# A change to a kernel

A Trainium2 kernel in raw Bass. Each change is traced through the code before it is run; then its result is given, and at the end why.

## The kernel

This version passes the check below. Parts that the changes do not touch are left out, as marked.

~~~python
from contextlib import ExitStack
import concourse.bass as bass
from concourse import mybir
ALU = mybir.AluOpType
ACT = mybir.ActivationFunctionType
AX = mybir.AxisListType
F32 = mybir.dt.float32
F32R = mybir.dt.float32r
BF16 = mybir.dt.bfloat16
I32 = mybir.dt.int32
P = 128
T = 512
# ... lines 13 to 15 left out
BETA_EPS = 1e-6
MASKED = -1e30
def raw(ap):
    return ap.bitcast(F32)
def two_block_kernel(nc, x_in, W_in, conv_w, conv_b, W_g, b_g, forget_base, W_out,
# ... lines 21 to 23 left out
    N, _, D = x_in.shape
    HR = W_out.shape[1]
    C2 = HR // 2
    TAPS = conv_w.shape[2]
# ... lines 28 to 30 left out
    NQ, _, DH = Wq.shape
    K0, K1 = 4, 2
    NB = N * J
    SCALE = float(D) ** -0.5
    assert D == P and I0 == 2 * P and I1 == 2 * P and T == x_in.shape[1]
    root = ExitStack()
    scope = [root]
    def sb(name, shape, dt=F32):
        return scope[-1].enter_context(nc.sbuf_tensor(name, shape, dt))
    def ps(name, shape, dt=F32):
        return scope[-1].enter_context(nc.psum_tensor(name, shape, dt))
    def sem(name):
# ... lines 43 to 48 stand in the diff
        return nc.tensor.matmul(dst, w_lo, m_hi, start=False, stop=stop)
    with root:
        xres = sb("xres", [P, NB, D])
        x_hi = sb("x_hi", [P, N * T], F32R)
        x_lo = sb("x_lo", [P, N * T], F32R)
        yT = sb("yT", [P, N * T])
        gT = sb("gT", [P, N * T], F32R)
        ident = sb("ident", [P, P])
        sel = sb("sel", [P, E0, P], F32R)
        s_const0 = sem("const_zeroed")
# ... lines 59 to 62 left out
        with scope[-1], nc.Block() as block:
            @block.sync
            def _(sp):
                for n in range(N):
                    sp.dma_start(xres[:, n * J:(n + 1) * J, :],
                                 x_in[n].rearrange("(j p) d -> p j d", p=P)).then_inc(s_xload, 16)
                sp.wait_ge(s_xload, 16 * N)
# ... lines 70 to 84 left out
        def norm_and_route(tag, E, K, router_load, router_transposed, bias_load):
            scope.append(ExitStack())
            with scope[-1]:
# ... lines 88 to 90 left out
                xn = sb(tag + "xn", [P, 2, J, D])
# ... lines 92 to 121 left out
                s_hi = sem(tag + "x_hi_ready")
# ... lines 123 to 129 left out
                with nc.Block() as block:
# ... lines 131 to 141 left out
                    def _(dve):
# ... lines 143 to 148 left out
                        nc.vector.tensor_scalar(rstd[:], mv[:, :, 1], LN_EPS, None, ALU.add).then_inc(s_var, 1)
# ... lines 150 to 159 left out
                        nc.vector.tensor_tensor(rw_lo[:, 0:E], rw[:, 0:E], raw(rw_hi[:, 0:E]),
                                                ALU.subtract).then_inc(s_rwh, 1)
# ... lines 162 to 164 left out
                        for n in range(N):
                            if n >= 2:
                                dve.wait_ge(s_tr, n - 1)
                            for j in range(J):
                                k = n * J + j
                                nc.vector.tensor_scalar(xn[:, n % 2, j, :], xres[:, k, :], mv[:, k, 0:1],
                                                        rstd[:, k:k + 1], ALU.subtract,
                                                        ALU.mult).then_inc(s_xn, 1)
                            if n >= 1:
                                dve.wait_ge(s_hi, n)
                                nc.vector.tensor_tensor(x_lo[:, (n - 1) * T:n * T], p_x[:, (n - 1) % 2, :],
                                                        raw(x_hi[:, (n - 1) * T:n * T]),
                                                        ALU.subtract).then_inc(s_lo, 1)
                        dve.wait_ge(s_hi, N)
                        nc.vector.tensor_tensor(x_lo[:, (N - 1) * T:N * T], p_x[:, (N - 1) % 2, :],
                                                raw(x_hi[:, (N - 1) * T:N * T]), ALU.subtract).then_inc(s_lo, 1)
# ... lines 181 to 188 left out
                        if bias_load is not None:
                            dve.wait_ge(s_rb, 16)
                            chain(nc.vector.tensor_tensor(lg[:, :, 0:E], p_lg[:, :, 0:E],
                                                          rb[:, 0:E].unsqueeze(1).broadcast_to([P, NB, E]), ALU.add))
# ... lines 193 to 195 left out
                        chain(nc.vector.tensor_tensor(lg[:, :, 0:E], lg[:, :, 0:E], over_experts(mx[:]), ALU.subtract))
                        dve.wait_ge(s_exp, 1)
                        chain(nc.vector.tensor_reduce(out=sm[:], in_=pr[:, :, 0:E], op=ALU.add, axis=AX.X))
                        chain(nc.vector.reciprocal(sm[:], sm[:]))
                        chain(nc.vector.tensor_tensor(pr[:, :, 0:E], pr[:, :, 0:E], over_experts(sm[:]), ALU.mult))
# ... lines 201 to 212 left out
                        chain(nc.vector.tensor_tensor(pr[:, :, 0:E], pr[:, :, 0:E], cut[:, :, 0:E], ALU.mult))
                        chain(nc.vector.tensor_reduce(out=sm[:], in_=pr[:, :, 0:E], op=ALU.add, axis=AX.X))
                        chain(nc.vector.reciprocal(sm[:], sm[:]))
                        chain(nc.vector.tensor_tensor(pr[:, :, 0:E], pr[:, :, 0:E], over_experts(sm[:]), ALU.mult))
                        chain(nc.vector.memset(c2[:], 0.0))
                        chain(nc.vector.tensor_copy(c_hi[:, :, 0:E], pr[:, :, 0:E]))
                        chain(nc.vector.tensor_copy(c2[:, :, 0:E], raw(c_hi[:, :, 0:E])))
                        nc.vector.tensor_tensor(c2[:, :, 16:16 + E], pr[:, :, 0:E], raw(c_hi[:, :, 0:E]),
                                                ALU.subtract).then_inc(s_c2, 1)
                    @block.scalar
                    def _(act):
                        act.wait_ge(s_var, 1)
                        nc.scalar.activation(rstd[:], rstd[:], ACT.Sqrt).then_inc(s_std, 1)
                        for n in range(N):
                            act.wait_ge(s_tr, n + 1)
                            nc.scalar.activation(x_hi[:, n * T:(n + 1) * T], p_x[:, n % 2, :],
                                                 ACT.Copy).then_inc(s_hi, 1)
                        act.wait_ge(s_rt, 3)
                        nc.scalar.activation(pr[:, :, 0:E], lg[:, :, 0:E], ACT.Exp).then_inc(s_exp, 1)
                        for n in range(N):
                            act.wait_ge(s_gt, n + 1)
                            nc.scalar.activation(gT[:, n * T:(n + 1) * T], p_g[:, n % 2, :],
                                                 ACT.Copy).then_inc(s_gc, 1)
                    @block.tensor
                    def _(pe):
# ... lines 238 to 240 left out
                        for n in range(N):
# ... lines 242 to 249 left out
                        for k in range(NB):
                            if k % J == 0:
                                pe.wait_ge(s_lo, k // J + 1)
                            last = mm3(p_lg[:, k, 0:E], x_hi[:, k * P:(k + 1) * P], x_lo[:, k * P:(k + 1) * P],
# ... lines 254 to 256 left out
                        for n in range(N):
# ... lines 258 to 263 left out
            scope.pop()
        norm_and_route("a_", E0, K0, router_w, False,
                       router_b.rearrange("(a e) -> a e", a=1).broadcast_to([P, E0]))
        scope.append(ExitStack())
        with scope[-1]:
            win_raw = sb("win_raw", [C2, 4, D])
            wg_raw = sb("wg_raw", [C2, 4, HR])
            wout_raw = sb("wout_raw", [D, HR])
            win_hi = sb("win_hi", [D, 4, C2], F32R)
# ... lines 273 to 280 stand in the diff
            fb = sb("fb", [C2, 2])
# ... lines 282 to 301 stand in the diff
            p_i = ps("p_i", [P, 2, T])
            s_ld = sem("r_weights_loaded")
            s_wt = sem("r_weights_transposed")
            s_wh = sem("r_weights_high")
            s_wl = sem("r_weights_low")
            s_small = sem("r_small_step")
            s_sp = sem("r_softplus_step")
            pad = TAPS - 1
            with nc.Block() as block:
                @block.sync
                def _(sp):
# ... lines 313 to 316 left out
                    with nc.allow_non_contiguous_dma(reason="a few hundred bias values"):
                        sp.dma_start(cb[:], conv_b.rearrange("(c p) -> p c", p=C2)).then_inc(s_ld, 16)
                        sp.dma_start(bg[:], b_g.rearrange("(c p) -> p c", p=C2)).then_inc(s_ld, 16)
# ... lines 320 to 322 left out
                def _(pe):
                    pe.wait_ge(s_ld, 7 * 16)
                    for c in range(4):
                        last = nc.tensor.transpose(p_gate[:, 0, c * C2:(c + 1) * C2], win_raw[:, c, :],
                                                   ident[0:C2, 0:C2])
                    last.then_inc(s_wt, 1)
                    for hc in range(2):
                        for gc in range(4):
                            last = nc.tensor.transpose(p_f[0:C2, hc, gc * C2:(gc + 1) * C2],
                                                       wg_raw[:, gc, hc * C2:(hc + 1) * C2], ident[0:C2, 0:C2])
                    last.then_inc(s_wt, 1)
                    for hc in range(2):
                        last = nc.tensor.transpose(p_i[0:C2, 0, hc * P:(hc + 1) * P],
                                                   wout_raw[:, hc * C2:(hc + 1) * C2], ident[:])
                    last.then_inc(s_wt, 1)
                splits = [
                    (lambda: win_hi[:].rearrange("p a b -> p (a b)"), lambda: win_lo[:].rearrange("p a b -> p (a b)"),
                     lambda: p_gate[:, 0, 0:4 * C2], 1),
                    (lambda: wg_hi[:, 0:4, :].rearrange("p a b -> p (a b)"), lambda: wg_lo[:, 0:4, :].rearrange("p a b -> p (a b)"),
# ... lines 342 to 349 stand in the diff
                    for hi, lo, src, need in splits:
                        act.wait_ge(s_wt, need)
                        nc.scalar.activation(hi(), src(), ACT.Copy).then_inc(s_wh, 1)
                    act.wait_ge(s_ld, 7 * 16)
                    nc.scalar.activation(spt[:], fb[:], ACT.Abs).then_inc(s_sp, 1)
                    act.wait_ge(s_sp, 1)
                    nc.scalar.activation(spt[:], spt[:], ACT.Exp, scale=-1.0).then_inc(s_sp, 1)
                    act.wait_ge(s_sp, 2)
                    nc.scalar.activation(spt[:], spt[:], ACT.Ln, bias=1.0).then_inc(s_sp, 1)
                @block.vector
                def _(dve):
                    for k, (hi, lo, src, need) in enumerate(splits):
                        dve.wait_ge(s_wh, k + 1)
# ... lines 363 to 369 stand in the diff
                    dve.wait_ge(s_small, 1)
# ... lines 371 to 377 stand in the diff
            s_xl = sem("r_conv_low")
            s_fi = sem("r_gates_projected")
            s_tf = sem("r_forget_tanh")
            s_ti = sem("r_input_tanh")
            s_al = sem("r_alpha")
            s_a2 = sem("r_alpha_squared")
            s_be = sem("r_beta")
            s_gl = sem("r_gelu")
# ... lines 386 to 489 stand in the diff
            s_l = sem(tag + "weights_low")
            return s_h, s_l
# ... lines 492 to 503 stand in the diff
                p_gate = ps(tag + "p_gate", [P, 2, T])
                p_acc = ps(tag + "p_acc", [P, T])
                p_tr = ps(tag + "p_tr", [P, T])
                B = 1 if gated else 2
                s_up = sem(tag + "up_done")
                s_h = sem(tag + "activated")
                s_lin = sem(tag + "linear_gated")
                s_g = sem(tag + "gated")
                s_hi = sem(tag + "gated_high")
                s_lo = sem(tag + "gated_low")
                s_dn = sem(tag + "down_done")
                s_ys = sem(tag + "tile_sum")
                s_tr = sem(tag + "tile_transposed")
                s_xr = sem(tag + "residual_added")
                s_out = sem(tag + "stored")
                def blocks(run):
                    run(0, first=True, last=False)
                    yield 1, N - 1
                    run(N - 1, first=False, last=True)
# ... lines 523 to 529 stand in the diff
                            pe.wait_ge(s_g, q + 1)
                            nc.tensor.matmul(p_gate[:, e % 2, :], sel[:, e, :], gT[:, tile_cols(n)],
                                             start=True, stop=True)
                            pe.wait_ge(s_h, q + 1)
                            for c in range(2):
                                last = mm3(p_up[:, e % B, c, :], up_hi[:, e, c, :], up_lo[:, e, c, :], x_h, x_l)
                            last.then_inc(s_up, 1)
                            if gated:
                                pe.wait_ge(s_g, q + 2)
                                for c in range(2):
                                    last = mm3(p_lin[:, 0, c, :], lin_hi[:, e, c, :], lin_lo[:, e, c, :], x_h, x_l)
                                last.then_inc(s_lin, 1)
                        def down(n, e):
                            pe.wait_ge(s_lo, n * E + e + 3)
                            if e == 0:
                                pe.wait_ge(s_ys, n + 1)
                                for k, b in enumerate((b2_hi, b2_lo)):
# ... lines 547 to 554 stand in the diff
                            pe.wait_ge(s_xr, n + 1)
                            for j in range(J):
                                last = nc.tensor.transpose(p_tr[:, j * P:(j + 1) * P], ys[:, j * P:(j + 1) * P],
                                                           ident[:])
# ... lines 559 to 574 stand in the diff
                        with pe.Fori(1, N - 1) as n:
                            tile(n, False, False)
                        tile(N - 1, False, True)
                    @block.scalar
                    def _(act):
                        act.sem_inc(s_h, B)
                        def activate(n, e):
                            q = n * E + e
                            act.wait_ge(s_up, q + 1)
                            act.wait_ge(s_g, q + 1)
                            for c in range(2):
                                last = nc.scalar.activation(h[:, e % 2, c, :], p_up[:, e % B, c, :], act_fn,
                                                            bias=bias_up[:, e, c:c + 1])
                            last.then_inc(s_h, 1)
                        def high(n, e):
# ... lines 590 to 596 stand in the diff
                            for k in range(1, E + 1):
                                if k < E:
                                    activate(n, k)
                                elif not last:
                                    activate(n + 1, 0)
                                high(n, k - 1)
                        tile(0, True, False)
                        with act.Fori(1, N - 1) as n:
                            tile(n, False, False)
                        tile(N - 1, False, True)
                    @block.vector
                    def _(dve):
                        dve.sem_inc(s_g, 2)
                        dve.sem_inc(s_lo, 2)
                        dve.sem_inc(s_ys, 1)
                        dve.sem_inc(s_xr, 1)
                        def gate(n, e):
                            q = n * E + e
                            dve.wait_ge(s_h, q + B + 1)
                            dve.wait_ge(s_lo, q + 1)
                            if not gated:
                                nc.vector.tensor_tensor(g[:, e % 2, :, :], h[:, e % 2, :, :],
                                                        p_gate[:, e % 2, :].unsqueeze(1).broadcast_to([P, 2, T]),
                                                        ALU.mult).then_inc(s_g, 1)
                            else:
                                nc.vector.tensor_tensor(h[:, e % 2, :, :], h[:, e % 2, :, :],
                                                        p_gate[:, e % 2, :].unsqueeze(1).broadcast_to([P, 2, T]),
                                                        ALU.mult).then_inc(s_hg, 1)
                                dve.wait_ge(s_hg, q + 1)
                                dve.wait_ge(s_lin, q + 1)
                                for c in range(2):
                                    last = nc.vector.scalar_tensor_tensor(
                                        out=g[:, e % 2, c, :], in0=p_lin[:, 0, c, :], scalar=bias_lin[:, e, c:c + 1],
                                        in1=h[:, e % 2, c, :], op0=ALU.add, op1=ALU.mult)
                                last.then_inc(s_g, 1)
                        def low(n, e):
# ... lines 633 to 642 stand in the diff
                            dve.wait_ge(s_tr, n + 1)
                            rows = xres[:, bass.ds(n * J, J), :]
                            nc.vector.tensor_tensor(rows, p_tr[:].rearrange("p (j d) -> p j d", j=J), rows,
                                                    ALU.add).then_inc(s_xr, 1)
                        def tile(n, first, last):
                            if first:
                                gate(n, 0)
                            for k in range(1, E + 1):
                                if k < E:
                                    gate(n, k)
# ... lines 653 to 659 stand in the diff
                            if last:
                                tile_sum(n)
                                residual(n)
                        s_hg = s_halfgated
                        tile(0, True, False)
                        with dve.Fori(1, N - 1) as n:
                            tile(n, False, False)
                        tile(N - 1, False, True)
                    if store:
                        @block.sync
                        def _(sp):
                            with sp.Fori(0, N) as n:
                                sp.wait_ge(s_xr, n + 2)
                                sp.dma_start(out[bass.ds(n, 1)].rearrange("a (j p) d -> p (a j) d", p=P),
                                             xres[:, bass.ds(n * J, J), :]).then_inc(s_out, 16)
                            sp.wait_ge(s_out, 16 * N)
            scope.pop()
        s_halfgated = sem("half_gated")
        def split_parts(parts, s_hi, s_lo, block, before=0, s_before=None):
            @block.scalar
            def _(act):
                if s_before is not None:
                    act.wait_ge(s_before, before)
                for hi, lo, src in parts:
                    nc.scalar.activation(hi, src, ACT.Copy).then_inc(s_hi, 1)
            @block.vector
            def _(dve):
                for k, (hi, lo, src) in enumerate(parts):
                    dve.wait_ge(s_hi, k + 1)
                    nc.vector.tensor_tensor(lo, src, raw(hi), ALU.subtract).then_inc(s_lo, 1)
        scope.append(ExitStack())
        with scope[-1]:
# ... lines 692 to 696 left out
            b2_hi = sb("b2_hi", [P, D], F32R)
            b2_lo = sb("b2_lo", [P, D], F32R)
            scope.append(ExitStack())
            with scope[-1]:
# ... lines 701 to 703 left out
                b2_raw = sb("b2_raw", [P, D])
# ... lines 705 to 710 left out
                with nc.Block() as block:
# ... lines 712 to 728 left out
                    def _(act):
                        act.wait_ge(s_ew, 5 * 16)
                        for hi, lo, src in parts:
                            nc.scalar.activation(hi, src, ACT.Copy).then_inc(s_ewh, 1)
                    @block.vector
                    def _(dve):
                        nc.vector.memset(b2_raw[:], 0.0).then_inc(s_b2z, 1)
                        for k, (hi, lo, src) in enumerate(parts):
                            dve.wait_ge(s_ewh, k + 1)
                            nc.vector.tensor_tensor(lo, src, raw(hi), ALU.subtract).then_inc(s_ewl, 1)
# ... lines 739 to 741 left out
            experts("e0_", E0, w1_hi, w1_lo, b1T, None, None, None, w2_hi, w2_lo, b2_hi, b2_lo, ACT.Gelu, False)
# ... lines 743 to 745 left out
        with scope[-1]:
            wq_raw = sb("wq_raw", [D, NQ, DH])
            wk_raw = sb("wk_raw", [D, DH])
            wv_raw = sb("wv_raw", [D, DH])
            wp_raw = sb("wp_raw", [NQ * DH, D])
            bp_col = sb("bp_col", [D, 1])
            wq_rep = sb("wq_rep", [D, NQ // 2, 2, 4, DH])
            wk_rep = sb("wk_rep", [D, 8, DH])
            wv_rep = sb("wv_rep", [D, 8, DH])
            wq_hi = sb("wq_hi", [D, NQ // 2, P], F32R)
            wq_lo = sb("wq_lo", [D, NQ // 2, P], F32R)
            wk_hi = sb("wk_hi", [D, P], F32R)
            wk_lo = sb("wk_lo", [D, P], F32R)
            wv_hi = sb("wv_hi", [D, P], F32R)
            wv_lo = sb("wv_lo", [D, P], F32R)
            wp_hi = sb("wp_hi", [D, P], F32R)
            wp_lo = sb("wp_lo", [D, P], F32R)
# ... lines 763 to 806 left out
            with nc.Block() as block:
                @block.sync
                def _(sp):
# ... lines 810 to 813 left out
                    with nc.allow_non_contiguous_dma(reason="128 bias values"):
# ... lines 815 to 838 left out
                def _(dve):
                    dve.wait_ge(s_al_, 5 * 16)
                    nc.vector.tensor_copy(wq_rep[:].rearrange("p a b c d -> p (a b) c d"),
                                          wq_raw[:].unsqueeze(2).broadcast_to([D, NQ, 4, DH])).then_inc(s_rep, 1)
                    nc.vector.tensor_copy(wk_rep[:], wk_raw[:].unsqueeze(1).broadcast_to([D, 8, DH])).then_inc(s_rep, 1)
                    nc.vector.tensor_copy(wv_rep[:], wv_raw[:].unsqueeze(1).broadcast_to([D, 8, DH])).then_inc(s_rep, 1)
# ... lines 845 to 850 left out
                    nc.vector.tensor_scalar(q_m[:], bit[:, 0:1], -1.0, None, ALU.mult).then_inc(s_bits, 1)
                    nc.vector.tensor_scalar(k_m[:], bit[:, 1:2], -1.0, None, ALU.mult).then_inc(s_bits, 1)
                    nc.vector.memset(raw(kz[:]), 0.0)
# ... lines 854 to 859 left out
                    for k, (hi, lo, src) in enumerate(wparts):
                        dve.wait_ge(s_th, k + 1)
                        nc.vector.tensor_tensor(lo, src, raw(hi), ALU.subtract).then_inc(s_tl, 1)
                @block.scalar
                def _(act):
                    act.wait_ge(s_rep, 3)
                    act.wait_ge(s_al_, 5 * 16)
                    for hi, lo, src in wparts:
                        nc.scalar.activation(hi, src, ACT.Copy).then_inc(s_th, 1)
# ... lines 869 to 888 left out
            with nc.Block() as block:
                @block.tensor
                def _(pe):
                    with pe.Fori(0, N) as n:
# ... lines 893 to 897 left out
                        for w_hi_, w_lo_ in [(wk_hi[:], wk_lo[:])] + \
                                [(wq_hi[:, g, :], wq_lo[:, g, :]) for g in range(NQ // 2)] + [(wv_hi[:], wv_lo[:])]:
                            claim()
                            mm3(p_a[:], w_hi_, w_lo_, x_h, x_l).then_inc(s_pa, 1)
# ... lines 902 to 948 left out
                        mm3(p_a[:], wp_hi[:], wp_lo[:], at_hi[:], at_lo[:]).then_inc(s_yo, 1)
                @block.scalar
                def _(act):
                    act.sem_inc(s_ex, 1)
                    with act.Fori(0, N) as n:
                        act.wait_ge(s_pa, n * (NQ // 2 + 3) + 1)
                        nc.scalar.activation(ktmp[:], p_a[:], ACT.Copy).then_inc(s_pah, 1)
                        for g in range(NQ // 2):
                            act.wait_ge(s_pa, n * (NQ // 2 + 3) + 2 + g)
                            nc.scalar.activation(qtmp[:], p_a[:], ACT.Copy).then_inc(s_pah, 1)
                        for hd in range(NQ):
# ... lines 960 to 962 left out
                            nc.scalar.activation(ex[:, hd % 2, :], p_st[:, 0:1280], ACT.Exp,
                                                 scale=SCALE).then_inc(s_ex, 1)
                @block.vector
                def _(dve):
                    dve.sem_inc(s_pad, 1)
                    dve.sem_inc(s_mx, 1)
                    dve.sem_inc(s_at, 1)
                    with dve.Fori(0, N) as n:
                        dve.wait_ge(s_pah, n * (NQ // 2 + 1) + 1)
                        for half in range(2):
                            r = slice(64 * half, 64 * half + 64)
                            last = nc.vector.scalar_tensor_tensor(out=kz[r, half, :], in0=raw(ktmp[r, :]), scalar=k_m[r, :],
                                                                  in1=p_a[r, :], op0=ALU.mult, op1=ALU.add)
                        last.then_inc(s_pad, 1)
                        for g in range(NQ // 2):
                            dve.wait_ge(s_pah, n * (NQ // 2 + 1) + 2 + g)
                            nc.vector.scalar_tensor_tensor(out=qs[:, g, :], in0=raw(qtmp[:]), scalar=q_m[:],
                                                           in1=p_a[:], op0=ALU.mult, op1=ALU.add).then_inc(s_pad, 1)
# ... lines 981 to 1000 left out
                        nc.vector.tensor_copy(mx2[:, :, 0:NQ], raw(mx_hi[:])).then_inc(s_m2, 1)
                        nc.vector.tensor_tensor(mx2[:, :, NQ:2 * NQ], mxs[:], raw(mx_hi[:]), ALU.subtract).then_inc(s_m2, 1)
# ... lines 1003 to 1005 left out
                        dve.sem_inc(s_pad, 1)
                        for half in range(2):
# ... lines 1008 to 1012 left out
                            nc.vector.tensor_tensor(at[num, :], p_o[num, :], rd[num, :], ALU.mult).then_inc(s_at, 1)
# ... lines 1014 to 1016 left out
                        nc.vector.tensor_tensor(at_lo[:], at[:], raw(at_hi[:]), ALU.subtract).then_inc(s_all, 1)
                        dve.wait_ge(s_yo, n + 1)
                        nc.vector.tensor_scalar(yT[:, tile_cols(n)], p_a[:], bp_col[:], None,
                                                ALU.add).then_inc(s_pad, 1)
        scope.pop()
        scope.append(ExitStack())
        with scope[-1]:
# ... lines 1024 to 1030 left out
            b2b_hi = sb("b2b_hi", [P, D], F32R)
            b2b_lo = sb("b2b_lo", [P, D], F32R)
            scope.append(ExitStack())
            with scope[-1]:
# ... lines 1035 to 1040 left out
                b2b_raw = sb("b2b_raw", [P, D])
# ... lines 1042 to 1044 left out
                s_z = sem("m_zeroed")
# ... lines 1046 to 1054 left out
                with nc.Block() as block:
# ... lines 1056 to 1060 left out
                    def _(sp):
# ... lines 1062 to 1067 left out
                        sp.wait_ge(s_z, 2)
# ... lines 1069 to 1116 left out
                    def _(act):
                        for s in range(12):
                            act.wait_ge(s_w, s + 1)
                            nc.scalar.activation(target(s)[0], p_w[:, s % 4, :, :], ACT.Copy).then_inc(s_wh, 1)
                        act.wait_ge(s_l, NLD * 16)
                        nc.scalar.activation(b2b_hi[:], b2b_raw[:], ACT.Copy).then_inc(s_wh, 1)
                    @block.vector
                    def _(dve):
                        nc.vector.memset(br[:], 0.0).then_inc(s_z, 1)
                        nc.vector.memset(b2b_raw[:], 0.0).then_inc(s_z, 1)
# ... lines 1127 to 1131 left out
                        for s in range(12):
                            dve.wait_ge(s_wh, s + 1)
                            hi, lo = target(s)
                            nc.vector.tensor_tensor(lo, p_w[:, s % 4, :, :], raw(hi), ALU.subtract).then_inc(s_wl, 1)
                        dve.wait_ge(s_wh, 13)
                        nc.vector.tensor_tensor(b2b_lo[:], b2b_raw[:], raw(b2b_hi[:]), ALU.subtract).then_inc(s_wl, 1)
# ... lines 1138 to 1162 left out
~~~

## The check

Each version is built for the chip and then run in the instruction-level simulator with its race detector on. The run must end, and the outputs must be finite and agree with the reference within bounds. A version can fail by a data race, a semaphore race, a deadlock, NaN or inf, wrong values, a read of memory that it has not written, or a refusal by the build. The simulator fills memory that was never written with NaN and refuses most reads of bytes that still belong to an earlier tile. The race detector takes semaphore waits and drains, with what follows from them, as order. Queue order serves between TensorE's matmuls and transposes, except in the row-tile case below; on another engine it does not order a compute instruction's write after an earlier compute instruction's read, whatever the distance. It also counts as data races, when nothing orders them, two engines on one PSUM bank and 32-partition quadrant, reads included; two matmuls from different row tiles of one tiling mode into one bank and quadrant; and two Pool instructions in which different Q7 cores both read or both write the same 16 partitions, the cores being counted from each operand's start partition. A wait on an engine's compute instruction covers its earlier compute instructions. Most reads of SBUF or PSUM bytes last written under another tensor's name are refused, padding included.

## Change 1, to the kernel above

~~~diff
--- before.py
+++ after.py
@@ -43,6 +43,10 @@
         return root.enter_context(nc.semaphore(name))
     def tile_cols(n):
         return bass.ds(n * T, T)
+    def wait_apart(eng, semaphore, value):
+        eng.wait_ge(semaphore, 1)
+        eng.wait_ge(semaphore, value)
+        eng.wait_ge(semaphore, 1)
     def mm3(dst, w_hi, w_lo, m_hi, m_lo, start=True, stop=True):
         nc.tensor.matmul(dst, w_hi, m_hi, start=start, stop=False)
         nc.tensor.matmul(dst, w_hi, m_lo, start=False, stop=False)
@@ -273,8 +277,7 @@
             win_lo = sb("win_lo", [D, 4, C2], F32R)
             wg_hi = sb("wg_hi", [C2, 8, C2], F32R)
             wg_lo = sb("wg_lo", [C2, 8, C2], F32R)
-            wo_hi = sb("wo_hi", [C2, 2, D], F32R)
-            wo_lo = sb("wo_lo", [C2, 2, D], F32R)
+            wo = sb("wo", [C2, 2, D])
             cw = sb("cw", [C2, 2, TAPS])
             cb = sb("cb", [C2, 2])
             bg = sb("bg", [C2, 4])
@@ -282,20 +285,20 @@
             kf = sb("kf", [C2, 2])
             spt = sb("spt", [C2, 2])
             one_eps = sb("one_eps", [C2, 1])
-            xp = sb("xp", [C2, 2, 4 + T])
-            xb = sb("xb", [C2, 2, 2, T])
+            xp = sb("xp", [C2, 4, 4 + T])
+            cv = sb("cv", [C2, 2, T])
+            xb = sb("xb", [C2, 4, T])
             xb_hi = sb("xb_hi", [C2, 2, T], F32R)
             xb_lo = sb("xb_lo", [C2, 2, T], F32R)
             tf = sb("tf", [C2, 2, T])
-            ti = sb("ti", [C2, 2, T])
-            al = sb("al", [C2, 2, T])
+            ti = sb("ti", [C2, 4, T])
+            al = sb("al", [C2, 4, T])
+            sq = sb("sq", [C2, 2, T])
             be = sb("be", [C2, 2, T])
-            gl = sb("gl", [C2, 2, T])
+            gl = sb("gl", [C2, 4, T])
             xs = sb("xs", [C2, 2, T])
             hs = sb("hs", [C2, 2, T])
             z = sb("z", [C2, 2, T])
-            z_hi = sb("z_hi", [C2, 2, T], F32R)
-            z_lo = sb("z_lo", [C2, 2, T], F32R)
             p_gate = ps("p_gate", [P, 2, T])
             p_xb = ps("p_xb", [P, 2, T])
             p_f = ps("p_f", [P, 2, T])
@@ -342,8 +345,6 @@
                      lambda: p_f[0:C2, 0, 0:4 * C2], 2),
                     (lambda: wg_hi[:, 4:8, :].rearrange("p a b -> p (a b)"), lambda: wg_lo[:, 4:8, :].rearrange("p a b -> p (a b)"),
                      lambda: p_f[0:C2, 1, 0:4 * C2], 2),
-                    (lambda: wo_hi[:].rearrange("p a b -> p (a b)"), lambda: wo_lo[:].rearrange("p a b -> p (a b)"),
-                     lambda: p_i[0:C2, 0, 0:2 * P], 3),
                 ]
                 @block.scalar
                 def _(act):
@@ -363,7 +364,9 @@
                         nc.vector.tensor_tensor(lo(), src(), raw(hi()), ALU.subtract).then_inc(s_wl, 1)
                     dve.wait_ge(s_ld, 7 * 16)
                     nc.vector.memset(xp[:], 0.0)
-                    nc.vector.memset(one_eps[:], 1.0 + BETA_EPS)
+                    nc.vector.memset(one_eps[:], (1.0 + BETA_EPS) / 4)
+                    dve.wait_ge(s_wt, 3)
+                    nc.vector.tensor_copy(wo[:].rearrange("p a b -> p (a b)"), p_i[0:C2, 0, 0:2 * P])
                     nc.vector.tensor_scalar(bg[:], bg[:], 0.5, None, ALU.mult)
                     nc.vector.tensor_scalar(kf[:], fb[:], 0.0, None, ALU.max).then_inc(s_small, 1)
                     dve.wait_ge(s_sp, 3)
@@ -371,7 +374,8 @@
                     nc.vector.tensor_tensor(kf[:], kf[:], spt[:], ALU.add).then_inc(s_small, 1)
                     dve.wait_ge(s_small, 2)
                     nc.vector.tensor_scalar(kf[:], kf[:], -ALPHA_SCALE / 2, None, ALU.mult).then_inc(s_small, 1)
-            s_proj = sem("r_projected")
+            s_a = sem("r_input_projected")
+            s_g = sem("r_gate_projected")
             s_xp = sem("r_conv_input")
             s_xb = sem("r_conv_step")
             s_xh = sem("r_conv_high")
@@ -386,104 +390,159 @@
             s_u = sem("r_scan_input_step")
             s_h = sem("r_scanned")
             s_z = sem("r_gated")
-            s_zh = sem("r_gated_high")
-            s_zl = sem("r_gated_low")
             s_y = sem("r_output")
             s_yc = sem("r_output_stored")
+            def both(buf, n):
+                return buf[:, bass.ds((n % 2) * 2, 2), :]
+            def chunk(buf, n, c):
+                return buf[:, bass.ds((n % 2) * 2 + c, 1), :]
             with nc.Block() as block:
                 @block.tensor
                 def _(pe):
-                    def project(n):
+                    def project_input(n):
                         for c in range(2):
                             last = mm3(p_xb[0:C2, c, :], win_hi[:, 2 + c, :], win_lo[:, 2 + c, :],
                                        x_hi[:, tile_cols(n)], x_lo[:, tile_cols(n)])
-                        last.then_inc(s_proj, 1)
+                        last.then_inc(s_a, 1)
                     def project_gate(n):
                         for c in range(2):
                             last = mm3(p_gate[0:C2, c, :], win_hi[:, c, :], win_lo[:, c, :],
                                        x_hi[:, tile_cols(n)], x_lo[:, tile_cols(n)])
-                        last.then_inc(s_proj, 1)
-                    with pe.Fori(0, N) as n:
-                        pe.wait_ge(s_yc, n + 1)
-                        project(n)
-                        project_gate(n)
+                        last.then_inc(s_g, 1)
+                    def gates(n):
                         pe.wait_ge(s_xl, n + 1)
+                        pe.wait_ge(s_ti, 2 * n + 1)
                         for gc in range(4):
                             dst = (p_f if gc < 2 else p_i)[0:C2, gc % 2, :]
                             for hc in range(2):
                                 last = mm3(dst, wg_hi[:, 4 * hc + gc, :], wg_lo[:, 4 * hc + gc, :],
                                            xb_hi[:, hc, :], xb_lo[:, hc, :], start=hc == 0, stop=hc == 1)
                         last.then_inc(s_fi, 1)
-                        pe.wait_ge(s_zl, n + 1)
+                    def output(n):
+                        pe.wait_ge(s_yc, n + 1)
+                        pe.wait_ge(s_z, n + 1)
                         for hc in range(2):
-                            last = mm3(p_xb[:, 0, :], wo_hi[:, hc, :], wo_lo[:, hc, :], z_hi[:, hc, :], z_lo[:, hc, :],
-                                       start=hc == 0, stop=hc == 1)
+                            last = nc.tensor.matmul(p_xb[:, 0, :], wo[:, hc, :], z[:, hc, :],
+                                                    start=hc == 0, stop=hc == 1)
                         last.then_inc(s_y, 1)
+                    def turn(n, before=True, after=2):
+                        gates(n)
+                        if before:
+                            pe.wait_ge(s_xp, n + min(after, 1) + 1)
+                            output(n - 1)
+                        if after == 2:
+                            pe.wait_ge(s_xp, n + 2)
+                            pe.wait_ge(s_yc, n + 1)
+                            project_input(n + 2)
+                        if after >= 1:
+                            pe.wait_ge(s_gl, n + 1)
+                            project_gate(n + 1)
+                    pe.sem_inc(s_y, 1)
+                    project_input(0)
+                    project_gate(0)
+                    pe.wait_ge(s_xp, 1)
+                    project_input(1)
+                    turn(0, before=False)
+                    with pe.Fori(1, N - 2) as n:
+                        turn(n)
+                    turn(N - 2, after=1)
+                    turn(N - 1, after=0)
+                    output(N - 1)
                 @block.scalar
                 def _(act):
                     act.sem_inc(s_yc, 1)
-                    with act.Fori(0, N) as n:
-                        act.wait_ge(s_proj, 2 * n + 1)
-                        nc.scalar.activation(xp[:, :, pad:pad + T], p_xb[0:C2, :, :], ACT.Copy).then_inc(s_xp, 1)
-                        act.wait_ge(s_proj, 2 * n + 2)
-                        nc.scalar.activation(gl[:], p_gate[0:C2, :, :], ACT.Gelu).then_inc(s_gl, 1)
+                    act.sem_inc(s_ti, 1)
+                    def conv_input(n):
+                        wait_apart(act, s_a, n + 1)
+                        nc.scalar.activation(xp[:, bass.ds((n % 2) * 2, 2), pad:pad + T], p_xb[0:C2, :, :],
+                                             ACT.Copy).then_inc(s_xp, 1)
+                    def gelu(n):
+                        wait_apart(act, s_g, n + 1)
+                        nc.scalar.activation(both(gl, n), p_gate[0:C2, :, :], ACT.Gelu).then_inc(s_gl, 1)
+                    def gates(n):
                         act.wait_ge(s_fi, n + 1)
                         for c in range(2):
                             nc.scalar.activation(tf[:, c, :], p_f[0:C2, c, :], ACT.Tanh, bias=bg[:, c:c + 1],
                                                  scale=0.5).then_inc(s_tf, 1)
                         for c in range(2):
-                            nc.scalar.activation(ti[:, c, :], p_i[0:C2, c, :], ACT.Tanh, bias=bg[:, 2 + c:3 + c],
-                                                 scale=0.5).then_inc(s_ti, 1)
+                            nc.scalar.activation(chunk(ti, n, c), p_i[0:C2, c:c + 1, :], ACT.Tanh,
+                                                 bias=bg[:, 2 + c:3 + c], scale=0.5).then_inc(s_ti, 1)
                         for c in range(2):
-                            act.wait_ge(s_tf, 2 * n + c + 1)
-                            nc.scalar.activation(al[:, c, :], tf[:, c, :], ACT.Exp, bias=kf[:, c:c + 1],
+                            wait_apart(act, s_tf, 2 * n + c + 1)
+                            nc.scalar.activation(chunk(al, n, c), tf[:, c:c + 1, :], ACT.Exp, bias=kf[:, c:c + 1],
                                                  scale=kf[:, c:c + 1]).then_inc(s_al, 1)
-                        act.wait_ge(s_al, 2 * n + 2)
-                        nc.scalar.activation(be[:], al[:], ACT.Square).then_inc(s_a2, 1)
+                        wait_apart(act, s_al, 2 * n + 2)
+                        nc.scalar.activation(sq[:], both(al, n), ACT.Square).then_inc(s_a2, 1)
+                        act.wait_ge(s_u, 2 * n + 1)
                         act.wait_ge(s_a2, n + 1)
-                        nc.scalar.activation(be[:], be[:], ACT.Sqrt, bias=one_eps[:, 0:1],
-                                             scale=-1.0).then_inc(s_be, 1)
-                        act.wait_ge(s_y, n + 1)
+                        nc.scalar.activation(be[:], sq[:], ACT.Sqrt, bias=one_eps[:, 0:1],
+                                             scale=-0.25).then_inc(s_be, 1)
+                    def store(n):
+                        wait_apart(act, s_y, n + 2)
                         nc.scalar.activation(yT[:, tile_cols(n)], p_xb[:, 0, :], ACT.Copy).then_inc(s_yc, 1)
+                    def turn(n, before=True, after=2):
+                        gates(n)
+                        if before:
+                            store(n - 1)
+                        if after == 2:
+                            conv_input(n + 2)
+                        if after >= 1:
+                            gelu(n + 1)
+                    conv_input(0)
+                    gelu(0)
+                    conv_input(1)
+                    turn(0, before=False)
+                    with act.Fori(1, N - 2) as n:
+                        turn(n)
+                    turn(N - 2, after=1)
+                    turn(N - 1, after=0)
+                    store(N - 1)
                 @block.vector
                 def _(dve):
-                    with dve.Fori(0, N) as n:
+                    def convolve(n):
                         dve.wait_ge(s_xp, n + 1)
                         for k in range(TAPS):
                             for c in range(2):
-                                tap = xp[:, c, pad - k:pad - k + T]
+                                tap = xp[:, bass.ds((n % 2) * 2 + c, 1), pad - k:pad - k + T]
                                 w = cw[:, c, TAPS - 1 - k:TAPS - k]
+                                steps = [cv[:, c:c + 1, :], chunk(xb, n, c)]
                                 if k == 0:
-                                    nc.vector.tensor_scalar(xb[:, 0, c, :], tap, w, cb[:, c:c + 1], ALU.mult,
+                                    nc.vector.tensor_scalar(steps[0], tap, w, cb[:, c:c + 1], ALU.mult,
                                                             ALU.add).then_inc(s_xb, 1)
                                 else:
-                                    dve.wait_ge(s_xb, 2 * TAPS * n + 2 * (k - 1) + c + 1)
-                                    nc.vector.scalar_tensor_tensor(out=xb[:, k % 2, c, :], in0=tap, scalar=w,
-                                                                   in1=xb[:, (k - 1) % 2, c, :], op0=ALU.mult,
+                                    dve.wait_ge(s_xb, n * (2 * TAPS) + 2 * (k - 1) + c + 1)
+                                    nc.vector.scalar_tensor_tensor(out=steps[k % 2], in0=tap, scalar=w,
+                                                                   in1=steps[1 - k % 2], op0=ALU.mult,
                                                                    op1=ALU.add).then_inc(s_xb, 1)
-                        conv = xb[:, (TAPS - 1) % 2, :, :]
-                        dve.wait_ge(s_xb, 2 * TAPS * n + 2 * TAPS)
-                        nc.vector.tensor_copy(xb_hi[:], conv).then_inc(s_xh, 1)
+                        dve.wait_ge(s_xb, n * (2 * TAPS) + 2 * TAPS)
+                    def split(n):
+                        nc.vector.tensor_scalar(xb_hi[:], both(xb, n), 1.0, None, ALU.mult).then_inc(s_xh, 1)
                         dve.wait_ge(s_xh, n + 1)
-                        nc.vector.tensor_tensor(xb_lo[:], conv, raw(xb_hi[:]), ALU.subtract).then_inc(s_xl, 1)
-                        dve.wait_ge(s_ti, 2 * n + 2)
-                        nc.vector.scalar_tensor_tensor(out=xs[:], in0=ti[:], scalar=1.0, in1=conv, op0=ALU.add,
-                                                       op1=ALU.mult).then_inc(s_u, 1)
-                        dve.wait_ge(s_u, 2 * n + 1)
+                        nc.vector.tensor_tensor(xb_lo[:], both(xb, n), raw(xb_hi[:]), ALU.subtract).then_inc(s_xl, 1)
+                    def scan(n):
+                        dve.wait_ge(s_ti, 2 * n + 3)
+                        nc.vector.scalar_tensor_tensor(out=xs[:], in0=both(ti, n), scalar=1.0, in1=both(xb, n),
+                                                       op0=ALU.add, op1=ALU.mult).then_inc(s_u, 1)
+                        dve.wait_ge(s_u, 2 * n + 2)
                         dve.wait_ge(s_be, n + 1)
-                        nc.vector.scalar_tensor_tensor(out=xs[:], in0=xs[:], scalar=0.5, in1=be[:], op0=ALU.mult,
-                                                       op1=ALU.mult).then_inc(s_u, 1)
-                        dve.wait_ge(s_u, 2 * n + 2)
+                        nc.vector.tensor_tensor(xs[:], xs[:], be[:], ALU.mult).then_inc(s_u, 1)
+                        dve.wait_ge(s_u, 2 * n + 3)
                         for c in range(2):
-                            nc.vector.tensor_tensor_scan(hs[:, c, :], al[:, c, :], xs[:, c, :], 0.0, ALU.mult,
-                                                         ALU.add).then_inc(s_h, 1)
+                            nc.vector.tensor_tensor_scan(hs[:, c, :], al[:, bass.ds((n % 2) * 2 + c, 1), :].rearrange(
+                                "p a t -> p (a t)"), xs[:, c, :], 0.0, ALU.mult, ALU.add).then_inc(s_h, 1)
                         dve.wait_ge(s_h, 2 * n + 2)
                         dve.wait_ge(s_gl, n + 1)
-                        nc.vector.tensor_tensor(z[:], gl[:], hs[:], ALU.mult).then_inc(s_z, 1)
-                        dve.wait_ge(s_z, n + 1)
-                        nc.vector.tensor_copy(z_hi[:], z[:]).then_inc(s_zh, 1)
-                        dve.wait_ge(s_zh, n + 1)
-                        nc.vector.tensor_tensor(z_lo[:], z[:], raw(z_hi[:]), ALU.subtract).then_inc(s_zl, 1)
+                        dve.wait_ge(s_y, n + 1)
+                        nc.vector.tensor_tensor(z[:], both(gl, n), hs[:], ALU.mult).then_inc(s_z, 1)
+                    dve.sem_inc(s_u, 1)
+                    convolve(0)
+                    split(0)
+                    with dve.Fori(0, N - 1) as n:
+                        convolve(n + 1)
+                        dve.wait_ge(s_fi, n + 1)
+                        split(n + 1)
+                        scan(n)
+                    scan(N - 1)
         scope.pop()
         def split_weights(tag, parts):
             s_h = sem(tag + "weights_high")
@@ -492,12 +551,14 @@
         def experts(tag, E, up_hi, up_lo, bias_up, lin_hi, lin_lo, bias_lin, dn_hi, dn_lo, b2_hi, b2_lo, act_fn,
                     store):
             gated = lin_hi is not None
+            LAG = 3
+            BUFS = 4
             scope.append(ExitStack())
             with scope[-1]:
                 h = sb(tag + "h", [P, 2, 2, T])
                 g = sb(tag + "g", [P, 2, 2, T])
-                g_hi = sb(tag + "g_hi", [P, 2, 2, T], F32R)
-                g_lo = sb(tag + "g_lo", [P, 2, 2, T], F32R)
+                g_hi = sb(tag + "g_hi", [P, BUFS, 2, T], F32R)
+                g_lo = sb(tag + "g_lo", [P, BUFS, 2, T], F32R)
                 ys = sb(tag + "ys", [P, T])
                 p_up = ps(tag + "p_up", [P, 2, 2, T]) if not gated else ps(tag + "p_up", [P, 1, 2, T])
                 p_lin = ps(tag + "p_lin", [P, 1, 2, T]) if gated else None
@@ -523,7 +584,7 @@
                 with nc.Block() as block:
                     @block.tensor
                     def _(pe):
-                        pe.sem_inc(s_dn, 2)
+                        pe.sem_inc(s_dn, BUFS)
                         def up(n, e):
                             q = n * E + e
                             x_h, x_l = x_hi[:, tile_cols(n)], x_lo[:, tile_cols(n)]
@@ -547,8 +608,8 @@
                                     nc.tensor.matmul(p_acc[:], b[:], gT[:, tile_cols(n)],
                                                      start=k == 0, stop=False)
                             for c in range(2):
-                                last = mm3(p_acc[:], dn_hi[:, e, c, :], dn_lo[:, e, c, :], g_hi[:, e % 2, c, :],
-                                           g_lo[:, e % 2, c, :], start=False, stop=(e == E - 1 and c == 1))
+                                last = mm3(p_acc[:], dn_hi[:, e, c, :], dn_lo[:, e, c, :], g_hi[:, e % BUFS, c, :],
+                                           g_lo[:, e % BUFS, c, :], start=False, stop=(e == E - 1 and c == 1))
                             last.then_inc(s_dn, 1)
                         def turn_back(n):
                             pe.wait_ge(s_ys, n + 2)
@@ -559,16 +620,16 @@
                             last.then_inc(s_tr, 1)
                         def tile(n, first, last):
                             if first:
-                                up(n, 0)
-                                up(n, 1)
-                            for k in range(2, E + 2):
+                                for e in range(LAG):
+                                    up(n, e)
+                            for k in range(LAG, E + LAG):
                                 if k < E:
                                     up(n, k)
                                 elif not last:
                                     up(n + 1, k - E)
-                                if k == 5 and not first:
+                                if k == 6 and not first:
                                     turn_back(n - 1)
-                                down(n, k - 2)
+                                down(n, k - LAG)
                             if last:
                                 turn_back(n)
                         tile(0, True, False)
@@ -590,7 +651,7 @@
                             q = n * E + e
                             act.wait_ge(s_g, q + 3)
                             act.wait_ge(s_dn, q + 1)
-                            nc.scalar.activation(g_hi[:, e % 2, :, :], g[:, e % 2, :, :], ACT.Copy).then_inc(s_hi, 1)
+                            nc.scalar.activation(g_hi[:, e % BUFS, :, :], g[:, e % 2, :, :], ACT.Copy).then_inc(s_hi, 1)
                         def tile(n, first, last):
                             if first:
                                 activate(n, 0)
@@ -633,10 +694,11 @@
                             q = n * E + e
                             dve.wait_ge(s_hi, q + 1)
                             dve.wait_ge(s_dn, q + 1)
-                            nc.vector.tensor_tensor(g_lo[:, e % 2, :, :], g[:, e % 2, :, :], raw(g_hi[:, e % 2, :, :]),
+                            nc.vector.tensor_tensor(g_lo[:, e % BUFS, :, :], g[:, e % 2, :, :],
+                                                    raw(g_hi[:, e % BUFS, :, :]),
                                                     ALU.subtract).then_inc(s_lo, 1)
                         def tile_sum(n):
-                            dve.wait_ge(s_dn, n * E + E + 2)
+                            dve.wait_ge(s_dn, n * E + E + BUFS)
                             dve.wait_ge(s_xr, n + 1)
                             nc.vector.tensor_tensor(ys[:], p_acc[:], yT[:, tile_cols(n)], ALU.add).then_inc(s_ys, 1)
                         def residual(n):
@@ -653,7 +715,7 @@
                                 elif not last:
                                     gate(n + 1, 0)
                                 low(n, k - 1)
-                                if not first and k == 1:
+                                if not first and k == 2:
                                     tile_sum(n - 1)
                                 if not first and k == 6:
                                     residual(n - 1)
~~~

### Trace

1. Hunks in order.
 - `wait_apart`: three waits on one semaphore.
 - `wo_hi`/`wo_lo` become plain fp32 `wo`.
 - `xp`, `ti`, `al`, `gl` get four rows (two per parity of n); `xb` becomes four rows plus a new `cv`; new `sq`; `z_hi`/`z_lo` go.
 - `splits` loses its fourth entry; DVE copies `p_i` into `wo`; `one_eps` is divided by 4.
 - `s_proj` splits into `s_a` and `s_g`; `s_zh`/`s_zl` go; the recurrent block is software-pipelined over n.
 - `experts`: `LAG = 3`, `BUFS = 4`, `g_hi`/`g_lo` four slots, `s_dn` preset 4, `tile_sum` moves to k == 2 and `turn_back` to k == 6.

2. Weights. Who writes `wo` before its first read? `dve.wait_ge(s_wt, 3)` follows all transposes, since the third increment sits on the last `p_i` transpose; the copy then reads `p_i` with PE finished. ACT reads only `p_gate` and `p_f`, other banks. The removed entry took one `s_wh` and one `s_wl` increment with it, and DVE's waits run over the same shortened list. `wo` and `z` are both F32, so the output matmul has like operands. Both accumulate into `p_xb[:, 0, :]` with `start=hc == 0`, one group.

3. Arithmetic. Sqrt(0.25(1+eps) − 0.25·a²) is half the old root, and the 0.5 factor in the `xs` multiply was dropped. The values agree. `sq` replaces the in-place `be`. The convolution alternates `steps[k % 2]`; the last tap must land in `xb`, so TAPS must be even. Its value is an input shape; `xp` has width 4 + T and pad is TAPS − 1, which suits TAPS = 4: k = 0 `cv`, 1 `xb`, 2 `cv`, 3 `xb`.

4. PE recurrent counts. First trips: `project_input(0)` gives s_a 1, `project_gate(0)` s_g 1, `s_xp >= 1`, `project_input(1)` s_a 2. turn(0): `s_xl >= 1`, `s_ti >= 1` (preset), s_fi 1; `s_xp >= 2`, `s_yc >= 1` (preset), s_a 3; `s_gl >= 1`, s_g 2. turn(1): gates(1) needs s_xl 2 and s_ti 3; `s_xp >= 3` means conv_input(2) emptied `p_xb`; output(0) needs s_z 1 and gives s_y 2; then `s_yc >= 2` is store(0) before `project_input(3)`. Each `p_xb` overwrite therefore follows both ACT readers.
 Last trips: turn(N−2, after=1) waits s_xp N, exactly the N conv inputs; output(N−2) waits s_yc N−1 and output(N−1) waits N, both met by the preset plus stores.

5. Does the cycle ACT–PE–DVE close on itself? ACT turn(1) runs gates(1) before store(0). gates(1) needs s_fi 2, which needs split(1), which DVE issues before scan(0) after s_fi 1. `be` of n = 1 waits `s_u >= 3`: preset 1 plus the two steps of scan(0), which wait for ti and be of n = 0. Convolve(2) needs conv_input(2), issued in ACT turn(0). scan(1) waits `s_y >= 2` from output(0), reached once s_z is 1. Middle n has the same shape, and DVE's tail scan(N−1) needs s_y N from output(N−2), issued in PE turn(N−1). No ring appears.

6. Reuse of the double buffers.
 - `xp`: conv_input(n+2) overwrites what convolve(n) read; ACT has passed s_fi n+1, which follows split(n).
 - `ti`, `al`: gates(n) overwrites what scan(n−2) read; s_fi n+1 follows s_xl n+1, and split(n) is later on DVE than scan(n−2), so the wait covers it.
 - `gl`: gelu(n+1) follows store(n−1), whose `s_y` n+1 follows `s_z` n. At n = 0 slot 1 is fresh.
 - `xb_hi`: split(n+1) waits `s_fi >= n + 1`, so PE has read the old one.
 - `z`: written after `s_y >= n + 1`.

7. Same-engine write-after-read, which queue order does not give. `sq` at n = 1 replaces what Sqrt(0) read, and nothing waits on s_be on ACT. Is it a race? The Square of n = 1 comes after `wait_apart(act, s_tf, 3)`, a wait on an ACT instruction later than Sqrt(0); a wait covers earlier ones. Ordered. `tf` is rewritten after the s_al waits on its readers. `cv` and `xb` are rewritten after s_xb waits; `hs` after the next s_u wait, even for the last scan without a convolve before it. `be` follows `s_u >= 2 * n + 1`.

8. `wait_apart` waits for 1, then the value, then 1 again. The counters never fall, so the extra waits neither block nor weaken. Each of s_a, s_g, s_tf, s_al, s_y is raised by one engine.

9. Experts slots. `low(q)` and `high(q)` wait `s_dn >= q + 1`; with preset 4 that is down(q−4), the previous user of slot e % 4 when E is a multiple of 4. E is unseen; `k == 6` needs more than a few experts, and twelve equal weight pieces over three matrices fit 8 or 16. `tile_sum` waits nE + E + 4, all downs of tile n.

10. Experts order with lag 3. Gated, up(3) waits `s_g` q+2 = 5, gate(2); gate(2) needs up(2), already issued, and low(0), which needs only preset s_dn. At a tile edge: down(n−1, E−1) follows up(n, 2); up(n, 3) needs gate(n, 2), which DVE issues before `tile_sum(n-1)` at k == 2. Leaving it at k == 1 would have held gate(n, 2) back: `tile_sum` needs down(n−1, E−1), which follows up(n, 2), needing only gate(n, 1). Either position is live. Down(n, 0) waits `s_ys >= n + 1`, so `p_acc` is not overwritten early.
 At k == 6: `residual` needs turn_back, behind up(6), which needs gate(5) at most; low(5) needs down(1), issued at k = 4. That closes.

11. Space. `g_hi`/`g_lo` grow by 16 KiB per partition together, the recurrent block by roughly 15 KiB. N and E0 are not printed, so the total cannot be formed. PSUM in the experts stays at eight banks.

12. Weighing. No ordering gap, ring or wrong count was found. What stays open is unseen: SBUF room for the larger tiles, and the shape values of steps 3 and 9. The riskiest new access is the Square into `sq` over the previous Sqrt's read, closed by `wait_apart(act, s_tf, 2 * n + c + 1)`. The forecast is a pass, with a build refusal for space as the next likeliest result.

Verdict before the run: it passes the check (chance of passing: 82 in 100).

### Result

The version passed the check.

## Why change 1 passed

A near version failed with a data race:

~~~text
PsumBankConflict: PSUM bank conflict (core 0): PE WRITE(p_xb) and the earlier Activation READ(p_xb) both use PSUM bank 2, partitions 0-31, and nothing orders them: the earlier instruction is Activation instruction #101 and engine PE is only synchronized with Activation instructions through #100.
Prior Instruction I-1063 : ACT Activation wait:S[r_output]>=1 out=[dt.float32@yT_set+2560:[[4096, 128], [1, 512]]] in=[dt.float32@p_xb_set:[[1024, 128], [1, 512]], 0, 1, 0] func=ActivationFunctionType.Copy  update:S[r_output_stored]++1
[cut]
~~~

From that version to this one:

~~~diff
--- before.py
+++ after.py
@@ -420,4 +420,5 @@
                         last.then_inc(s_fi, 1)
                     def output(n):
+                        pe.wait_ge(s_yc, n + 1)
                         pe.wait_ge(s_z, n + 1)
                         for hc in range(2):
@@ -447,5 +448,4 @@
                     turn(N - 2, after=1)
                     turn(N - 1, after=0)
-                    pe.wait_ge(s_yc, N)
                     output(N - 1)
                 @block.scalar
~~~

The weak place is the shortened tail around `p_xb`. PE's `output(n)` overwrites the bank that ACT's `store(n-1)` reads. In the `Fori` turns the wait `pe.wait_ge(s_yc, n + 1)` before `project_input(n + 2)` already covers that store. `turn(N - 2, after=1)` has no `project_input`. Without a wait of its own, `output(N-2)` in `turn(N - 1, after=0)` has only `s_xl` and `s_xp` at N, `s_ti` at 2N-1, `s_gl` at N-1, `s_z` at N-1 and, from the last `Fori` turn, `s_yc` at N-2. All of these follow ACT work issued before `store(N-3)`.

The near version lacked that wait in `output`. Its `pe.wait_ge(s_yc, N)` guarded `output(N - 1)` alone. The message's row step 4096 gives N = 8 and its offset 2560 is tile 5, so the read is `store(N-3)`. The unnamed PE write is likely `output(6)`. PE was synchronized through #100, one short of #101.

Now `output(6)` waits for `s_yc` 7: the preset plus stores 0 to 5. `output(7)` waits for 8, so the removed wait is subsumed. The deciding rule, that two engines on one PSUM bank and quadrant need an order, is in the message; the Trainium skill's PSUM page states the same hazard.

On a chip. No chip run of this version is shown, and a pass in the simulator leaves that open.

The trace in hindsight. The forecast was right. Step 4 decided it: it counted `s_yc` N-1 before `output(N−2)` and N before `output(N−1)`. The near version had the second and failed for want of the first. Step 12 named the Square into `sq` as riskiest instead, a place step 7 had closed soundly.

Step 10 is false at "low(0), which needs only preset s_dn": `low` also waits `s_hi >= q + 1`, so it needs `high(0)`, which needs `gate(0)`; no ring follows.

Step 3 rested on an unprinted TAPS, step 9 on a guess at E, and step 11 on an unformed space total. The pass settles that these shapes build and run in the simulator, and that the space suffices.

To carry over. When a software-pipelined loop gets shortened last turns, list which waits vanish with the dropped stage and recheck every reuse of a PSUM bank that relied on them, here `output(N-2)` against `store(N-3)`.
